# A change to a kernel

A Trainium2 kernel in raw Bass. Each change is traced through the code before it is run; then its result is given, and at the end why.

## The inputs

From the reference program:

~~~python
kernel_name = 'mk_seq_preln_d1_jaxref_r4_938cf9'
~~~

The reference program's inputs, by name, type and shape:

~~~text
L0_attn_hidden_states: float32 [8, 512, 512]
L0_attn_wq_a: float32 [384, 512]
L0_attn_q_norm_w: float32 [384]
L0_attn_wq_b: float32 [3072, 384]
L0_attn_wkv_a: float32 [192, 512]
L0_attn_kv_norm_w: float32 [128]
L0_attn_wkv_b: float32 [4096, 128]
L0_attn_wo: float32 [512, 2048]
L0_ffn_gate_w: float32 [512, 1536]
L0_ffn_up_w: float32 [512, 1536]
L0_ffn_down_w: float32 [1536, 512]
L0_ffn_gate_scale: float32 [1536]
L0_ffn_up_scale: float32 [1536]
L0_ffn_down_scale: float32 [512]
~~~

## The kernel

This version passes the check below. Parts that the changes do not touch are left out, as marked.

~~~python
from contextlib import ExitStack
import concourse.bass as bass
import numpy as np
from concourse import mybir
F32 = mybir.dt.float32
F16 = mybir.dt.float16
F8 = mybir.dt.float8e4
I32 = mybir.dt.int32
U16 = mybir.dt.uint16
ALU = mybir.AluOpType
ACT = mybir.ActivationFunctionType
AX_X = mybir.AxisListType.X
P = 128
B, S, H = 8, 512, 512
NH = 16
# ... lines 16 to 19 left out
NT = S // P
NK = H // P
# ... lines 22 to 24 left out
EPS_LN = 1e-5
# ... lines 26 to 43 left out
N_VO_SETUP = 2
def chunk_of(i):
    return i - 1 if 1 <= i <= NC_HEADS else None
def ffn_chunk(c):
    if c == 0:
        return NC_HEADS
# ... lines 50 to 56 stand in the diff
HB = H // 2
N_BLK = 7
W_B11, W_B21, W_T1, W_T2, W_T3, W_T4, W_B22 = range(N_BLK)
N_EARLY = 4
X_E1, X_O1, X_O2, X_S3, X_S1, X_S2, X_S4 = range(N_BLK)
EARLY = [(X_E1, W_B11, 0, True), (X_O1, W_B21, 2, True), (X_S1, W_T1, 1, True), (X_S2, W_T2, 0, False)]
# ... lines 63 to 70 left out
RSQRT_OPS = 9
RMS_N = RSQRT_OPS
def build(nc, x, w_a, w_pe, w_nope, w_k, w_v, w_o, norm_cols, kv_norm_row, w_ffn,
          gate_scale, up_scale, down_scale, ident_d, cos_d, sin_d, out):
    ctx = ExitStack()
    with ctx:
        def sb(name, shape, dt):
            return ctx.enter_context(nc.sbuf_tensor(name, shape, dt))
        def sem(name):
            return ctx.enter_context(nc.semaphore(name))
# ... lines 81 to 83 left out
        WVO = sb("WVO", [P, NH, 2, H], F16)
# ... lines 85 to 93 left out
        bn = sb("bn", [P, NT, 6], F32)
        mv = sb("mv", [P, NT, 2], F32)
# ... lines 96 to 98 left out
        rs_t = sb("rs_t", [P, 8], F32)
# ... lines 100 to 108 left out
        row_sum = sb("row_sum", [P, NT], F32)
        row_sq = sb("row_sq", [P, NT], F32)
        ARENA_B = 109056
        arena = sb("arena", [P, ARENA_B // 4], F32)
        def carve(at, dt, *shape):
            size = {F32: 4, F16: 2, F8: 1, U16: 2}[dt]
            n = int(np.prod(shape))
            assert at % 4 == 0 and n * size % 4 == 0 and at + n * size <= ARENA_B, (at, shape)
# ... lines 117 to 133 left out
        XN2 = carve(o_pbuf, F32, NT, H)
        TH = carve(o_pbuf, F32, 2, S)
        GT = carve(o_pbuf + 4096, F32, 2, S)
        YT = carve(o_pbuf, F32, NT, H)
        FT = carve(o_pbuf + 8192, F32, 2, S)
        FU = carve(o_pbuf + 12288, F16, 4, 2, S)
        DSC = carve(o_pbuf + 20480, F32, H)
        o_misc = take(6656)
        CT = carve(o_misc + 4608, F16, 2, S)
# ... lines 143 to 175 left out
        XR = carve(o_xr, F32, NT, H)
        XN = carve(o_xn, F32, NT, H)
        XT1 = carve(o_xn, F16, 2, NT, NK, P)
        STG = carve(o_xt, F16, 2, NT, H)
        STG_FIRST = WFF[:, 3 * NK * FF - 2 * NT * H:].rearrange("p (a t h) -> p a t h", a=2, t=NT)
        assert at[0] <= ARENA_B, at[0]
# ... lines 182 to 187 left out
        assert 8 * n_blk == 2 * N_DUO * 2 * H
# ... lines 189 to 198 left out
        o_gk = (3 * NK * FF - 2 * NT * H) // 2
        g_k = wff32[:, o_gk:o_gk + NH * KL].rearrange("p (h n) -> p h n", h=NH)
        g_kn = carve(o_qpe + 1024 + 4 * NH * KL, F32, KL)
        o_gv = (3 * NK * FF - 2 * NT * H) // 2 - NH * KL
# ... lines 203 to 206 left out
        f_b16 = [carve(o_misc + 2 * FC * i, F16, FC) for i in range(2)]
        f_clip = carve(o_misc + 4 * FC, F16, FC)
        def f_set(c):
            return c % 2 + (2 if c >= NC_HEADS else 0)
        bank = [ctx.enter_context(nc.psum_tensor(f"bank{i}", [P, 512], F32)) for i in range(4, 8)]
        SC = ctx.enter_context(nc.psum_tensor("scores", [P, 4, 512], F32))
        BQ, BC, BO, BT = bank
        OBANK = tuple(v[:, :] for v in (BO, BT, BC, BO))
        OBANK_END = tuple(v[:, :] for v in (BO, BT, BC, BQ))
        LAST_OUT = (SC[:, 2], SC[:, 3], BQ[:, :], BC[:, :])
        VBANK_END = ((BQ[:, :], BC[:, :]), (SC[:, 0], SC[:, 1]))
        RBANK = (BO[:, :], BT[:, :])
        SETUP_KBANK = (BQ, BT, BC, BO)
        KBANK = (SC[:, 0], SC[:, 1], SC[:, 3], BO)
        QBANK = (BQ, BQ, SC[:, 2], BT)
        VBANK_LAST = (BQ, BC)
        VBANK_LATE = (BQ, SC[:, 2])
        DBANK = (BO, BT, BC)
        def order_of_duo(b, j):
            return b * (NH * NT) + 8 * j + (NT if j == N_DUO - 1 else 0)
        def order_of_head(b, h):
            return b * (NH * NT) + (8 * (N_DUO - 1) if h == NH - 2 else (NH - 1) * NT)
# ... lines 229 to 240 left out
        def any_bank(n):
            return SC[:, n, :] if n < 4 else bank[n - 4][:, :]
        s = {n: sem(n) for n in (
# ... lines 244 to 246 left out
            "ln_chain", "set_chain", "rms_chain", "k_chain",
# ... lines 248 to 250 left out
            "lat", "qap", "qah", "qal", "mxr", "shift",
            "sp", "ex", "ph", "pl", "den", "rden", "ctp", "cth", "ctl", "outp", "outr",
            "gu", "th", "gt", "ft", "fh", "fl", "dn", "yt", "yo", "yv",
            "sq", "t_plain", "t_sum", "t_hi", "t_lo", "t_out", "dsn", "rdn", "nm", "nm3", "x_hi", "x_sum", "x_lo", "w_early", "w_late",
# ... lines 255 to 262 left out
        class Chain:
            def __init__(self, eng, name, base):
                self.eng, self.sem, self.base, self.n = eng, s[name], base, 0
            def add(self, ins):
                self.n += 1
                ins.then_inc(self.sem, 1)
            def wait(self):
                self.eng.wait_ge(self.sem, self.base + self.n)
            def link(self, ins):
                self.add(ins)
                self.wait()
        def tile(t):
            return slice(t * P, (t + 1) * P)
        def mul3(pe, dst, ls, rs, first, last):
            pe.matmul(dst, lhsT=ls(0), rhs=rs(0), start=first, stop=False)
            pe.matmul(dst, lhsT=ls(0), rhs=rs(1), start=False, stop=False)
            return pe.matmul(dst, lhsT=ls(1), rhs=rs(0), start=False, stop=last)
        def latent_banks(setup):
            q = [BO] + [SC[:, t] for t in range(1, NT)] if setup else list(QBANK)
            return {"q": q, "k": list(SETUP_KBANK) if setup else list(KBANK)}
        def latents_order(setup):
            return [(w, t) for w in "qk" for t in range(NT)] if setup else LATENTS
        def GBANK(c):
            return BO if c == 1 else BQ
        def UBANK(c):
            return BT if c == 1 else BC
# ... lines 289 to 309 left out
        def ab_step(m):
            hq, j = m // NQ, m % NQ
            dst = (BQ, BC, BT)[m][:, :] if m < N_AB_FIRST else SC[:, m % 3, :]
# ... lines 313 to 318 left out
        def _(sp):
# ... lines 320 to 346 left out
            def prob_rows_hi(g, par, half):
                two = slice(2 * half, 2 * half + 2)
                sp.wait_ge(s["ph"], NT * g + 2 * half + 2)
# ... lines 350 to 352 left out
            def prob_rows_lo(g, par, half):
                two = slice(2 * half, 2 * half + 2)
                sp.wait_ge(s["pl"], 2 * g + half + 1)
# ... lines 356 to 416 left out
            def query_rows(a, half):
                two = slice(2 * half, 2 * half + 2)
                for p, made in enumerate(("qsh", "qsl")):
                    sp.wait_ge(s[made], a * NT + 2 * half + 2)
# ... lines 421 to 442 left out
            def early_blocks(b, j):
                if j == 0:
                    sp.wait_ge(s["t_out"], 16 * N_DUO)
                    sp.wait_ge(s["outp"], b * (NH * NT))
                else:
                    sp.wait_ge(s["outp"], order_of_duo(b, j - 1) + N_EARLY)
                sp.dma_start(WB[:, :, 0:N_EARLY], w_duo[j, :, :, 0:N_EARLY]).then_inc(s["w_early"], 16)
            def late_blocks(b, j):
                if j > 0:
                    sp.wait_ge(s["outp"], order_of_duo(b, j - 1) + 8)
                sp.dma_start(WB[:, :, N_EARLY:], w_duo[j, :, :, N_EARLY:]).then_inc(s["w_late"], 16)
            def batch(b, last, first=False, plain=False, ahead=True):
                base = b * NH
                stg = STG_FIRST if first else STG
                for i in range(NH):
# ... lines 458 to 475 left out
                    if i == (0 if plain else 1) and not first:
                        sp.wait_ge(s["stored"], b * (16 * NT))
                        sp.dma_start(XR, xb[bass.ds(b, 1)].rearrange("a p t d -> (a p) t d")).then_inc(s["ld_res"], 16)
# ... lines 479 to 492 left out
                sp.dma_start(DSC, down_scale.rearrange("(a d) -> a d", a=1).broadcast_to((P, H))).then_inc(s["ld_dsc"], 16)
# ... lines 494 to 516 left out
                for t in range(NT):
# ... lines 518 to 521 left out
                    sp.dma_start(ob[bass.ds(b, 1), :, t].rearrange("a p d -> (a p) d"), XR[:, t]).then_inc(s["stored"], 16)
# ... lines 523 to 533 left out
            sp.dma_start(XR, x[0].rearrange("(t p) d -> p t d", p=P)).then_inc(s["ld_res"], 16)
# ... lines 535 to 549 left out
        def _(pe):
            def absorbed_weights(m):
# ... lines 552 to 554 left out
                if m < N_AB_FIRST:
                    pe.wait_ge(s["lat"], NT + (1, 3, 3)[m])
                elif m < 2 * N_AB_FIRST:
                    pe.wait_ge(s["lat"], m % 3 + 1)
# ... lines 559 to 568 left out
            def output_weights(h):
                if h == 0:
                    pe.wait_ge(s["ld_v"], 16)
                if h == NH - 1:
                    pe.wait_ge(s["outr"], (h - 2) * NT)
                elif h > 1:
                    pe.wait_ge(s["outr"], (h - 2) * NT + 2)
# ... lines 576 to 583 left out
            def latent(which, t, setup=False):
                xt = (lambda p, k: XT[:, p, k, tile(t)]) if setup else (lambda p, k: XT1[:, p, t, k, :])
                c0, c1 = (0, QL) if which == "q" else (QL, NA)
                dst = latent_banks(setup)[which][t][:, 0:c1 - c0]
                for k in range(NK):
                    m = mul3(pe, dst, lambda p: xt(p, k), lambda p: WA[:, p, k, c0:c1], k == 0, k == NK - 1)
                m.then_inc(s["qkv"], 1)
# ... lines 591 to 603 left out
            def setup_latents():
# ... lines 605 to 609 left out
                for t in range(NT):
                    if t == NT - 1:
                        pe.wait_ge(s["lat"], 1)
# ... lines 613 to 657 left out
            def scores(b, pair, par):
# ... lines 659 to 661 left out
                for t in range(NT):
                    if b >= B_PLAIN and 0 < pair * 2 + par < NH - 1:
                        pe.wait_ge(s["ex"], g * NT + (t - NT + 1))
                    elif not (isinstance(pair, int) and pair == 0 and par == 0):
                        pe.wait_ge(s["ph"], g * NT + (t - NT + 1))
                    elif isinstance(b, int) and b == 0:
# ... lines 668 to 671 left out
                    pe.matmul(SC[:, t, :], lhsT=Q1[rows, par, tile(t)], rhs=KB[rows, :], start=True, stop=False)
                for t in range(NT):
                    dst = SC[:, t, :]
                    pe.matmul(dst, lhsT=Q1[:, par, tile(t)], rhs=KA[:, :], start=False, stop=False)
                    mul3(pe, dst, lambda p: QA[:, par, p, tile(t)], lambda p: KT[:, p, :], False, True).then_inc(s["sp"], 1)
            def values(b, pair, par, dst=BC):
                g, n = b * NH + pair * 2 + par, b * N_CT + pair * 2 + par
                if b >= B_PLAIN and dst is BC:
# ... lines 680 to 682 left out
                    if h >= 3:
                        pe.wait_ge(s["outr"], order_of_duo(b, (h - 3) // 2) + (2 if h % 2 else 8))
                    else:
                        pe.wait_ge(s["outr"], b * (NH * NT))
                elif not (isinstance(g, int) and g == 0 or dst is BQ):
                    pe.wait_ge(s["outr"], g * NT)
# ... lines 689 to 707 left out
            def last_values(b, half):
                late = b >= B_PLAIN
                values_by_halves(b, 1, VBANK_LATE if late else VBANK_LAST, (
                    (s["outr"], order_of_duo(b, N_DUO - 1)) if late else (s["ctl"], b * N_CT + NH - 1),
                    (s["ph"], (b * NH + NH - 1) * NT + 3) if late else (s["outr"], (b * NH + NH - 2) * NT + 3)), (half,))
            def end_project_out(b, k, half):
# ... lines 714 to 717 left out
                for t in (2 * half, 2 * half + 1):
                    if k == 0:
                        pe.wait_ge(s["outr"], order_of_head(b, h) + (t - 2 if t < 3 else 0))
                    elif half:
                        pe.wait_ge(s["outr"], order_of_duo(b, N_DUO - 1) + (0 if t == 2 else 8))
                    mul3(pe, (OBANK_END, LAST_OUT)[k][t], lambda p: CT[:, p, tile(t)], lambda p: WVO[:, h, p, :], True,
                         True).then_inc(s["outp"], 1)
            def end_of_attention(b):
                final = NH // 2 - 1
                scores(b, final, 0)
                values(b, final - 1, 0)
                duo_early(b, N_DUO - 2, last=True)
                scores(b, final, 1)
                values(b, final - 1, 1)
                ph = (b * NH + NH - 1) * NT
                values_by_halves(b, 0, (BQ[:, :], BQ[:, :]), ((s["outr"], order_of_duo(b, N_DUO - 2) + 2),))
                duo_late(b, N_DUO - 2)
                last = ((s["ph"], ph + 1), (s["ph"], ph + 2))
# ... lines 736 to 739 left out
                pe.wait_ge(s["ph"], ph + NT)
                end_project_out(b, 1, 0)
                duo_late(b, N_DUO - 1, last=True)
                values_by_halves(b, 1, VBANK_END[1], last, (1,))
                end_project_out(b, 1, 1)
            def project_out(b, pair, par):
# ... lines 746 to 748 left out
                else:
                    w = lambda p: WVO.rearrange("p h a n -> p (h a n)")[:, bass.ds(h * (2 * H) + p * H, H)]
                final = isinstance(h, int) and h == NH - 1
                n = b * N_CT + h + 1
                for t in range(NT):
                    if t == 0:
                        pe.wait_ge(s["cth"], n)
                        pe.wait_ge(s["ctl"], n)
                    if t == 2 and final:
                        pe.wait_ge(s["cth"], n + 1)
                        pe.wait_ge(s["ctl"], n + 1)
                    if b >= B_PLAIN and (t < 3 or final):
                        pe.wait_ge(s["outr"], order_of_head(b, h) + (t - 2 if t < 3 else 1))
                    elif b < B_PLAIN and t == 3:
                        pe.wait_ge(s["outr"], g * NT + 1)
                    mul3(pe, (OBANK_END if b >= B_PLAIN and not final else OBANK)[t], lambda p: CT[:, p, tile(t)], w, True, True).then_inc(s["outp"], 1)
            def duo_product(j, x, w, bank, start):
                for t in range(2):
                    dst = bank[:, t * HB:(t + 1) * HB]
                    for m, (p, q) in enumerate(((0, 0), (0, 1), (1, 0))):
                        r = pe.matmul(dst, lhsT=XP[j % 2][:, p, x, tile(t)], rhs=WB[:, q, w, :],
                                      start=(start and t == 0 and m == 0), stop=(m == 2), skip_group_check=True)
                return r
            def duo_early(b, j, parts=range(N_EARLY), last=False):
                n, base = (b - B_PLAIN) * N_DUO + j + 1, order_of_duo(b, j)
                for k, (x, w, bk, start) in enumerate(EARLY):
                    if k not in parts:
                        continue
                    if k == 0:
                        pe.wait_ge(s["w_early"], 16 * n)
                        pe.wait_ge(s["ctl"], b * N_CT + 2 * j + 2)
                        pe.wait_ge(s["outr"], base - (3 if j == N_DUO - 1 else 0))
# ... lines 781 to 784 left out
                    elif x == X_O1:
                        pe.wait_ge(s["cth"], b * N_CT + min(2 * j + 3, 2 * N_DUO))
                        pe.wait_ge(s["ctl"], b * N_CT + min(2 * j + 3, 2 * N_DUO))
                        pe.wait_ge(s["outr"], base - (1 if j == N_DUO - 1 else 0))
                    if x == X_S2:
                        pe.wait_ge(s["outr"], base + 1)
                    duo_product(j, x, w, BQ if x == X_O1 and last else DBANK[bk], start).then_inc(s["outp"], 1)
            def duo_late(b, j, last=False):
                n, base = (b - B_PLAIN) * N_DUO + j + 1, order_of_duo(b, j)
                pe.wait_ge(s["w_late"], 16 * n)
                if not last:
                    pe.wait_ge(s["outr"], base + 4)
                for x, w, bk, start in (LATE[1:] + LATE[:1]) if last else LATE:
                    if last:
                        pe.wait_ge(s["outr"], base + (4 if x == X_S3 else 3))
                    if x == X_O2:
                        pe.wait_ge(s["cth"], b * N_CT + min(2 * j + 4, 2 * N_DUO))
                        pe.wait_ge(s["ctl"], b * N_CT + min(2 * j + 4, 2 * N_DUO))
                    duo_product(j, x, w, DBANK[bk], start).then_inc(s["outp"], 2 if x == X_S3 else 1)
            def duo_step(b, i):
# ... lines 805 to 814 left out
                elif i >= 5:
                    duo_late(b, (i - 5) // 2)
# ... lines 817 to 830 left out
            def attention(b, last, first):
# ... lines 832 to 851 left out
                elif first:
# ... lines 853 to 861 left out
                final = NH // 2 - 1
                if first:
                    output_weights(NH - 2)
                scores(b, final, 0)
                if first:
                    output_weights(NH - 1)
                if b >= B_PLAIN:
                    values(b, final - 1, 0)
                    duo_early(b, N_DUO - 2, (0,))
                else:
                    values(b, final - 1, 1)
                lat = (b + 1) * (2 * NT)
                pe.wait_ge(s["xt1"], (b + 1) * 64)
                pe.wait_ge(s["qal"], base + NH)
                latent("q", 0)
                if b >= B_PLAIN:
                    duo_early(b, N_DUO - 2, (1, 2, 3))
                scores(b, final, 1)
                if first:
                    pe.wait_ge(s["w_lo"], N_W + NH)
                if b >= B_PLAIN:
                    values(b, final - 1, 1)
                else:
                    project_out(b, final - 1, 1)
                pe.wait_ge(s["lat"], lat + 1)
                values(b, final, 0, BQ)
                if b >= B_PLAIN:
                    duo_late(b, N_DUO - 2)
                ph = (base + NH - 1) * NT
                pe.wait_ge(s["ph"], ph + 1)
                latent("k", 0)
                pe.wait_ge(s["ph"], ph + 2)
                latent("k", 1)
                project_out(b, final, 0)
                if b >= B_PLAIN:
# ... lines 897 to 912 stand in the diff
                u = b + 1
                def rounded(n):
                    if first:
                        pe.wait_ge(s["f_free"], n)
                def first_gates(half, chunks):
                    rounded(2)
                    c0, c1 = 2 * half * P, 2 * half * P + 2 * P
                    for p, made in enumerate(("xth", "xtl")):
                        pe.wait_ge(s[made], u * NT + c1 // P)
                        for c in chunks:
                            if last and half == 0 and p == 0:
                                pe.wait_ge(s["outr"], B * NH * NT - (2 if c else 0))
# ... lines 925 to 941 left out
                def down(c):
# ... lines 943 to 945 left out
                    for t in range(NT):
                        for p in range(2):
                            m = pe.matmul(SC[:, t, :], lhsT=FU[:, c % 4, p, tile(t)], rhs=WD[:, c, :],
# ... lines 949 to 953 left out
                def downs_by_tile(order):
                    for c, t in order:
# ... lines 956 to 958 left out
                        for p in range(2):
                            m = pe.matmul(SC[:, t, :], lhsT=FU[:, c % 4, p, tile(t)], rhs=WD[:, c, :], start=False,
# ... lines 961 to 966 left out
                if last:
                    pe.wait_ge(s["ph"], B * NH * NT)
                    pe.wait_ge(s["outr"], order_of_duo(b, N_DUO - 1) + 7)
                    keep_warm(4, SC[:, 2])
                    for t in range(2):
                        x_transposes(u, t, XN2)
                    keep_warm(3, SC[:, 3])
                    first_gates(0, (1, 0))
                    keep_warm(6, SC[:, 0])
                    for t in range(2, NT):
                        x_transposes(u, t, XN2)
                    keep_warm(3, SC[:, 0])
                    first_gates(1, (0, 1))
                else:
                    for t in range(NT):
# ... lines 982 to 988 stand in the diff
                for c in range(1, NF):
                    if c == 1 and not last:
                        pe.wait_ge(s["lat"], (b + 1) * (2 * NT) + 2 * NT)
                    if c > 1 or not last:
                        gate_up(c)
                    if last and c == NF - 2:
                        downs_by_tile(FIRST_DOWNS)
                    elif c >= 2 and not (last and c == NF - 1):
# ... lines 997 to 1022 left out
        def _(act):
# ... lines 1024 to 1061 left out
            def x_hi(u, tiles=range(NT)):
                for t in tiles:
                    act.wait_ge(s["xtp"], u * NT + t + 1)
                    act.activation(XT[:, 0, :, tile(t)], SC[:, t, :].rearrange("p (k n) -> p k n", k=NK), ACT.Copy,
                                   scale=XS).then_inc(s["xth"], 1)
            def latent(a, i, setup=False):
                which, t = latents_order(setup)[i]
                n, raw = (QL, QN[:, t, :]) if which == "q" else (KL, KRAW[:, t, :])
                src = latent_banks(setup)[which][t]
                act.wait_ge(s["qkv"], a * (2 * NT) + (i + 1))
                if not (setup and i == 0):
                    act.wait_ge(s["ssq"], a * (2 * NT) + i)
                col = 0 if which == "q" else 1
                act.activation(JUNK[:, 0:n], src[:, 0:n], ACT.Square, scale=float(PROJ / np.sqrt(n)),
                               accum_out=ss[:, t, col:col + 1]).then_inc(s["ssq"], 1)
                act.activation(raw, src[:, 0:QL if which == "q" else KL + DR], ACT.Copy).then_inc(s["lat"], 1)
# ... lines 1078 to 1128 left out
            def probs(g, par, first, landed=None, context_of=None):
                for t in range(NT):
# ... lines 1131 to 1133 left out
                    if not first and t % 2 == 0:
                        act.wait_ge(s["pl"], 2 * g - 1 + t // 2)
# ... lines 1136 to 1139 left out
                    act.activation(PH[:, par, t, :], SC[:, t, :], ACT.Exp, scale=EXP_SCALE,
                                   bias=shift[:, t:t + 1]).then_inc(s["ph"], 1)
            def probs_divided(b, i):
                g, par, n = b * NH + i, i % 2, (b - B_PLAIN) * (2 * N_DUO) + i
                for t in range(NT):
                    act.wait_ge(s["shift"], NT * g + t + 1)
                    if i > 1 and t % 2 == 0:
                        act.wait_ge(s["pl"], 2 * (b * NH + exps_free(i)) + 1 + t // 2)
# ... lines 1148 to 1151 left out
                for t in range(NT):
# ... lines 1153 to 1157 left out
                    if t == NT - 1 or t == NT - 2 and i < N_TWO:
                        act.wait_ge(s["nm3"], by_pool(b, i, t))
                        act.activation(PH[:, par, t, :], exps(i)[:, t, :], ACT.Copy).then_inc(s["ph"], 1)
                    else:
                        act.activation(PH[:, par, t, :], exps(i)[:, t, :], ACT.Copy,
                                       scale=rden_duo[:, par, t:t + 1]).then_inc(s["ph"], 1)
# ... lines 1164 to 1176 left out
            def sum_hi(j):
                act.wait_ge(s["t_sum"], 10 * (j + 1))
                act.wait_ge(s["outp"], (NH + 2 * j + 2) * NT)
# ... lines 1180 to 1182 left out
            def context_hi(b, i):
                j = i // 2
                act.wait_ge(s["cth"], b * N_CT + i + 1)
                if i % 2 == 0:
                    act.wait_ge(s["outp"], b * (NH * NT) + max(0, 8 * j - 8))
                    act.activation(XP[j % 2][:, 0, X_E1], BC[:, 0:HB], ACT.Copy, scale=1.0 / NS).then_inc(s["x_hi"], 1)
                else:
                    x = slice(X_O1, X_O2 + 1)
                    act.activation(XP[j % 2][:, 0, x], BC[:, :].rearrange("p (m n) -> p m n", m=2), ACT.Copy,
                                   scale=1.0 / NS).then_inc(s["x_hi"], 1)
            def context_half_hi(b, half):
# ... lines 1194 to 1196 left out
                act.wait_ge(s["outp"], order_of_head(b, NH - 2) + 2 + 2 * half)
                act.activation(CT[:, 0, cols], VBANK_END[1][half][:, cols], ACT.Copy, scale=CS).then_inc(s["cth"], 1)
            def squares(b, t, made):
                if t == 0:
                    act.wait_ge(s["pl"], (b + 1) * 2 * NH)
                act.wait_ge(s["outr"], made)
                act.activation(XN2[:, t, :], XR[:, t, :], ACT.Square, scale=-float(H), bias=row_sum[:, t:t + 1],
                               accum_out=row_sq[:, t:t + 1]).then_inc(s["sq"], 1)
            def next_rows_hi(b, t):
                act.wait_ge(s["x32"], b * NT + t + 1)
                if t == 0:
                    act.wait_ge(s["qpel"], (b + 1) * N_ROT)
                    act.wait_ge(s["pl"], 2 * (b * NH + STG_STEPS[0]))
# ... lines 1210 to 1212 left out
            def attention(b, last, first, plain):
# ... lines 1214 to 1228 left out
                elif plain:
# ... lines 1230 to 1242 left out
                elif plain:
# ... lines 1244 to 1255 left out
                for k in range(2):
# ... lines 1257 to 1269 left out
                    if not last:
                        latent(b + 1, k)
# ... lines 1272 to 1274 left out
                elif plain:
                    sum_hi(N_DUO - 1)
                if last:
                    made = order_of_duo(b, N_DUO - 1)
                    context_half_hi(b, 0)
                    context_half_hi(b, 1)
                    squares(b, 0, made + 6)
                    squares(b, 1, made + 7)
                    x_hi(b + 1, (0, 1))
                    squares(b, 2, made + 11)
# ... lines 1285 to 1295 stand in the diff
                x_hi(b + 1, (2, 3))
                latent(b + 1, 2 * NT - 1)
            def ffn(b, last, first):
                def tanh(c):
                    par = c % 2
                    act.wait_ge(s["gu"], 2 * (b * NF + c) + 1)
# ... lines 1302 to 1344 left out
            for i in range(3):
                latent(0, i, True)
# ... lines 1347 to 1349 left out
            for i in range(3, 6):
                latent(0, i, True)
            queries_hi(0, 0)
            queries_hi(0, 1)
            latent(0, 6, True)
            queries_hi(0, 2)
            queries_hi(0, 3)
            latent(0, 7, True)
# ... lines 1358 to 1367 left out
        def _(dve):
            def split_lo(dst, src, scale, hi):
                return dve.scalar_tensor_tensor(out=dst, in0=src, scalar=scale, in1=hi, op0=ALU.mult, op1=ALU.subtract)
# ... lines 1371 to 1390 left out
            def rsqrt(ch, v, n, eps, ops=range(RSQRT_OPS), at=0, out=None, scale=1.0, of=None):
                ve, y, t, u = rs_v[:, at:at + n], rs_y[:, at:at + n], rs_t[:, at:at + n], rs_u[:, at:at + n]
                as_v = (lambda a: a.rearrange("p (a b) -> p a b", a=v.shape[1])) if len(v.shape) == 3 else lambda a: a
                third = float(np.sqrt(0.375 * scale))
                for k in ops:
                    if k == 0 and of is not None:
                        ch.link(dve.tensor_scalar(as_v(ve), v, of, eps, ALU.mult, ALU.add))
                    elif k == 0:
                        ch.link(dve.tensor_scalar(as_v(ve), v, eps, None, ALU.add))
                    elif k == 1:
                        ch.link(dve.tensor_scalar(y.bitcast(I32), ve.bitcast(I32), -0.5, float(RSQRT_MAGIC), ALU.mult,
                                                  ALU.add))
                    elif k in (2, 6):
                        ch.link(dve.tensor_tensor(t, y, y, ALU.mult))
                    elif k == 3:
                        ch.link(dve.scalar_tensor_tensor(out=t, in0=t, scalar=third, in1=ve, op0=ALU.mult, op1=ALU.mult))
                    elif k == 4:
                        ch.link(dve.scalar_tensor_tensor(out=u, in0=t, scalar=-1.25 * scale / third, in1=t, op0=ALU.add,
                                                         op1=ALU.mult))
                    elif k == 5:
                        ch.link(dve.scalar_tensor_tensor(out=y, in0=u, scalar=1.875 * scale, in1=y, op0=ALU.add,
                                                         op1=ALU.mult))
                    elif k == 7:
                        ch.link(dve.scalar_tensor_tensor(out=t, in0=t, scalar=-0.5 / scale ** 2, in1=ve, op0=ALU.mult,
                                                         op1=ALU.mult))
                    else:
                        ch.link(dve.scalar_tensor_tensor(out=y if out is None else out, in0=as_v(t) if out is not None else t,
                                                         scalar=1.5, in1=as_v(y) if out is not None else y, op0=ALU.add,
                                                         op1=ALU.mult))
            LN_N = 9 + RSQRT_OPS
            LN2_N = 1 + RSQRT_OPS
            assert LN_N == 18
            def setup_stats():
                ch = Chain(dve, "ln_chain", 0)
# ... lines 1425 to 1427 left out
                ch.wait()
# ... lines 1429 to 1431 left out
                ch.wait()
                rsqrt(ch, mv[:, :, 1], NT, EPS_LN)
                assert ch.n == LN_N
            def layer_norm(dst, src, tiles=range(NT)):
                for t in tiles:
                    dve.tensor_scalar(dst[:, t, :], src[:, t, :], mv[:, t, 0:1], rs_y[:, t:t + 1], ALU.subtract,
                                      ALU.mult).then_inc(s["xn"], 1)
# ... lines 1439 to 1444 left out
            def next_norm(b, part):
                done = (0, 2, 4, 9, 15)[part]
                ch = Chain(dve, "ln1_chain", b * LN1_N + done)
                if part < 2:
# ... lines 1449 to 1451 left out
                    ch.wait()
                elif part == 2:
# ... lines 1454 to 1456 left out
                    ch.wait()
# ... lines 1458 to 1461 left out
            def next_rows(b, t):
                if t == 0:
                    dve.wait_ge(s["ln1_chain"], (b + 1) * LN1_N)
                dve.tensor_scalar(XN[:, t, :], XN[:, t, :], mv[:, t, 0:1], rs_x[:, t:t + 1], ALU.subtract,
                                  ALU.mult).then_inc(s["x32"], 1)
            def latents_norm(a, part):
# ... lines 1468 to 1470 left out
                ch = Chain(dve, "rms_chain", (a - 1) * RMS_N + first)
                rsqrt(ch, ss[:, :, :], 2 * NT, EPS_RMS, range(first, end), out=rs_s[:, :, :], scale=QS * PROJ)
                if end == RSQRT_OPS:
                    assert first + ch.n == RMS_N
                    dve.wait_ge(s["lat"], (a + 1) * 2 * NT)
            def setup_roots(col, first=0, end=RSQRT_OPS):
                if first == 0:
                    dve.wait_ge(s["ssq"], (col + 1) * NT)
                ch = Chain(dve, "set_chain", col * RMS_N + first)
                rsqrt(ch, ss[:, :, col], NT, EPS_RMS, range(first, end), at=col * NT, out=rs_s[:, :, col],
                      scale=QS * PROJ)
                if end == RSQRT_OPS:
                    dve.wait_ge(s["lat"], (col + 1) * NT)
# ... lines 1484 to 1516 left out
            def setup_queries_and_keys():
# ... lines 1518 to 1527 left out
                rot_products(0, 0, SC[:, 0, :])
                rot_products(0, 1, SC[:, 1, :])
                rot_products(0, 2, SC[:, 2, :])
# ... lines 1531 to 1534 left out
                rot_products(0, 3, SC[:, 3, :])
# ... lines 1536 to 1544 left out
            def maxima(g):
                for t in range(NT):
                    dve.wait_ge(s["sp"], NT * g + t + 1)
                    dve.tensor_reduce(mx[:, t:t + 1], SC[:, t, :], AX_X, ALU.max).then_inc(s["mxr"], 1)
                    dve.wait_ge(s["mxr"], NT * g + t + 1)
                    dve.tensor_scalar(shift[:, t:t + 1], mx[:, t:t + 1], -EXP_SCALE, LN_BOOST, ALU.mult,
                                      ALU.add).then_inc(s["shift"], 1)
            def sums_of_head(g, par, to=rden):
                dve.wait_ge(s["ex"], NT * g + NT)
                dve.tensor_scalar(dsum[:], esum[:, par, :], KS * VS * CS, None, ALU.mult).then_inc(s["den"], 1)
# ... lines 1555 to 1559 left out
            def context(n, cols, src=BC, hi=True):
                if hi:
                    dve.wait_ge(s["ctp"], n + 1)
                    dve.tensor_scalar(CT[:, 0, cols], src[:, cols], CS, None, ALU.mult).then_inc(s["cth"], 1)
                dve.wait_ge(s["cth"], n + 1)
                split_lo(CT[:, 1, cols], src[:, cols], CS, CT[:, 0, cols]).then_inc(s["ctl"], 1)
            def add_out(g, t, banks=OBANK, by=rden, sums=None):
                done = g * NT if g < B_PLAIN * NH else order_of_head(g // NH, g % NH)
                if t == 0:
                    dve.wait_ge(s["rden"], sums_done(g))
                    if g >= B_PLAIN * NH:
                        dve.wait_ge(s["outr"], done)
                dve.wait_ge(s["outp"], done + t + 1)
                dve.scalar_tensor_tensor(out=XR[:, t, :], in0=banks[t], scalar=by[:, t:t + 1],
                                         in1=XR[:, t, :], op0=ALU.mult, op1=ALU.add, accum_out=sums).then_inc(s["outr"], 1)
            def reciprocals(b, i, halves=range(2)):
                g, par = b * NH + i, i % 2
                for half in halves:
                    two = slice(2 * half, 2 * half + 2)
                    dve.wait_ge(s["ex"], NT * g + 2 * half + 2)
                    for t in (2 * half, 2 * half + 1):
                        dve.tensor_scalar(dsum_duo[:, par, t:t + 1], esum[:, par, t:t + 1], 1.0 / NS, None,
                                          ALU.mult).then_inc(s["dsn"], 1)
                    dve.wait_ge(s["dsn"], ((b - B_PLAIN) * (2 * N_DUO) + i) * 4 + 2 * half + 2)
                    dve.reciprocal(rden_duo[:, par, two], dsum_duo[:, par, two]).then_inc(s["rdn"], 1)
            def context_rows(b, i):
# ... lines 1586 to 1593 left out
                dve.tensor_scalar(x, BC[:, :].rearrange("p (m n) -> p m n", m=2), 1.0 / NS, None,
                                  ALU.mult).then_inc(s["cth"], 1)
            def context_lo(b, i):
                j, par = i // 2, i % 2
                dve.wait_ge(s["x_hi"], (b - B_PLAIN) * 2 * N_DUO + i + 1)
                if par:
                    x = slice(X_O1, X_O2 + 1)
                    split_lo(XP[j % 2][:, 1, x], BC[:, :].rearrange("p (m n) -> p m n", m=2), 1.0 / NS,
                             XP[j % 2][:, 0, x]).then_inc(s["ctl"], 1)
                else:
                    split_lo(XP[j % 2][:, 1, X_E1], BC[:, 0:HB], 1.0 / NS, XP[j % 2][:, 0, X_E1]).then_inc(s["ctl"], 1)
            def add_block(b, j, k, bank=None):
                base = order_of_duo(b, j)
                if j == 0 and k == 0:
                    dve.wait_ge(s["ld_res"], b * 16 + 16)
                dve.wait_ge(s["outp"], base + k + 1)
                if k == 0:
                    dve.wait_ge(s["outr"], base)
                if k in (1, 7):
                    dve.wait_ge(s["outr"], base + (1 if k == 1 else 5))
                add_to(k, DBANK[ADDS[k][0]] if bank is None else bank)
            def add_to(k, bank):
                _, i, n = ADDS[k]
                to = XR[:, 2 * i:2 * i + 2, n * HB:(n + 1) * HB]
# ... lines 1618 to 1624 stand in the diff
                for k in ks:
                    add_block(b, j, k)
            def duo_step(b, i):
                g = b * NH + i
                maxima(g)
                reciprocals(b, i, (0,))
# ... lines 1631 to 1637 left out
                if i >= 4 and i % 2 == 0:
                    duo_adds(b, (i - 4) // 2, (0,))
                if i == 5:
                    duo_adds(b, 0, (2, 3))
                if i >= 2:
                    context_lo(b, i - 2)
                if i >= 4 and i % 2 == 0:
                    duo_adds(b, (i - 4) // 2, (1,) if i == 4 else (1, 2, 3))
                elif i >= 5:
                    duo_adds(b, (i - 5) // 2, (4, 5, 6, 7))
            def head_step(i, b, par, ahead=True, chunk=None, part=None, weights=False, rot=None):
# ... lines 1649 to 1662 left out
                for t in range(NT):
                    add_out(g - 1, t)
# ... lines 1665 to 1671 left out
            def attention(b, last, first):
# ... lines 1673 to 1688 left out
                elif b < B_PLAIN:
# ... lines 1690 to 1701 left out
                        duo_step(b, i)
                        continue
                    head_step(i, b, i % 2, chunk=chunk_of(i) if first else None, part=part,
                              weights=first, rot=N_ROT - 1 if first and i == 2 else None)
                    if not first and 7 <= i < 7 + NT:
                        next_rows(b, i - 7)
# ... lines 1708 to 1714 stand in the diff
                        dve.wait_ge(s["rden"], sums_done(g))
                    dve.wait_ge(s["outp"], d + (5, 6, 11, 12)[t])
                    dve.wait_ge(s["outr"], d + (5, 5, 10, 10)[t])
                    dve.scalar_tensor_tensor(out=XR[:, t, :], in0=LAST_OUT[t], scalar=rden_end[:, t:t + 1],
                                             in1=XR[:, t, :], op0=ALU.mult, op1=ALU.add,
                                             accum_out=row_sum[:, t:t + 1]).then_inc(s["outr"], 1)
                def norm(half):
                    two = (2 * half, 2 * half + 1)
# ... lines 1723 to 1729 stand in the diff
                maxima(g - 1)
                qa_lo(g, 1)
                context_rows(b, NH - 4)
                add_block(b, N_DUO - 2, 0)
                add_block(b, N_DUO - 2, 1, BQ)
                context_lo(b, NH - 4)
                duo_adds(b, N_DUO - 2, (2, 3))
# ... lines 1737 to 1743 left out
                duo_adds(b, N_DUO - 2, (4, 5, 6, 7))
                for t in range(NT):
                    add_out(g - 1, t, OBANK_END)
                duo_adds(b, N_DUO - 1, (0,))
                context(n + 1, cols[0], VBANK_END[1][0], False)
                duo_adds(b, N_DUO - 1, (1, 2, 3))
# ... lines 1750 to 1764 left out
            def last_of_attention(b, first):
# ... lines 1766 to 1769 left out
                if b >= B_PLAIN:
                    qa_lo(g, 1)
                    context_rows(b, NH - 4)
                    duo_adds(b, N_DUO - 2, (0,))
                    context_lo(b, NH - 4)
                    duo_adds(b, N_DUO - 2, (1, 2, 3))
# ... lines 1776 to 1787 left out
                else:
                    for t in range(NT):
                        add_out(g - 2, t)
# ... lines 1791 to 1795 left out
                if b >= B_PLAIN:
                    duo_adds(b, N_DUO - 2, (4, 5, 6, 7))
                for t in range(NT):
                    add_out(g - 1, t, OBANK if b < B_PLAIN else OBANK_END)
                sums_of_head(g, 1)
                if first:
                    round_chunk(chunk_of(NH - 1))
                half_context = lambda half: context(n + half, slice(2 * half * P, 2 * half * P + 2 * P),
                                                    (VBANK_LAST if b < B_PLAIN else VBANK_LATE)[half])
# ... lines 1805 to 1824 stand in the diff
                def tile_step(c):
                    n, par = b * NF + c, c % 2
                    dve.wait_ge(s["th"], n + 1)
                    dve.scalar_tensor_tensor(out=GT[:, par, :], in0=TH[:, par, :], scalar=1.0, in1=GBANK(c)[:, :],
                                             op0=ALU.add, op1=ALU.mult).then_inc(s["gt"], 1)
                    dve.wait_ge(s["gt"], n + 1)
# ... lines 1831 to 1833 left out
                    dve.scalar_tensor_tensor(out=FT[:, par, :], in0=UBANK(c)[:, :], scalar=usc[:, c:c + 1],
                                             in1=GT[:, par, :], op0=ALU.mult, op1=ALU.mult).then_inc(s["ft"], 1)
                for c in range(NF):
                    made = ffn_made(c) if first else None
                    chunk = ffn_chunk(c) if first else None
                    if made is not None:
                        clip_chunk(made)
                    if chunk is not None and c != 2:
                        round_chunk(chunk)
                    if made is not None:
                        join_chunk(made)
# ... lines 1845 to 1872 left out
                for t in range(NT):
                    dve.wait_ge(s["dn"], b * (NF - 1 + NT) + NF - 1 + t + 1)
                    dve.scalar_tensor_tensor(out=YT[:, t], in0=SC[:, t, :], scalar=1.0 / FS, in1=DSC, op0=ALU.mult,
                                             op1=ALU.mult).then_inc(s["yt"], 1)
                    if last and t >= 2:
                        dve.wait_ge(s["yt"], b * NT + t + 1)
                        dve.tensor_tensor(XR[:, t, :], XR[:, t, :], YT[:, t], ALU.add).then_inc(s["yv"], 1)
# ... lines 1880 to 1891 left out
            cc = Chain(dve, "c_cols", 0)
            cc.add(dve.tensor_scalar(ncol[:, 0:NQ], ncol[:, 0:NQ], WS, None, ALU.mult))
            cc.add(dve.tensor_scalar(ncol[:, NQ:NQ + 1], ncol[:, NQ:NQ + 1], VS, None, ALU.mult))
# ... lines 1895 to 1898 left out
            cc.add(dve.scalar_tensor_tensor(out=usc[:], in0=usc[:], scalar=FS / (2 * XS * XS), in1=gsc[:],
                                            op0=ALU.mult, op1=ALU.mult))
            cc.wait()
            cc.link(dve.tensor_scalar(gsc[:], gsc[:], 0.5 / XS, None, ALU.mult))
# ... lines 1903 to 1908 left out
        def _(pool):
# ... lines 1910 to 1917 left out
            def keys_rotate(a):
                pool.wait_ge(s["lat"], (a + 1) * 2 * NT)
                kc = Chain(pool, "k_chain", a * 6)
# ... lines 1921 to 1924 left out
                kc.wait()
# ... lines 1926 to 1928 left out
                kc.wait()
# ... lines 1930 to 1935 left out
            def head(g, par, halves=range(2)):
                for half in halves:
                    two = slice(2 * half, 2 * half + 2)
                    pool.wait_ge(s["ex"], NT * g + 2 * half + 2)
                    pool.wait_ge(s["ph"], NT * g + 2 * half + 2)
                    pool.tensor_tensor(PL[:, par, two, :], P32[:, two, :], PH[:, par, two, :],
                                       ALU.subtract).then_inc(s["pl"], 1)
# ... lines 1943 to 1952 left out
            def next_norm(b, t, stg):
# ... lines 1954 to 1957 left out
                pool.tensor_scalar(XN[:, t, :], XN[:, t, :], mv[:, t, 0:1], rs_x[:, t:t + 1], ALU.subtract,
                                   ALU.mult).then_inc(s["x32"], 1)
# ... lines 1960 to 1997 left out
            def head_divided(b, i):
# ... lines 1999 to 2001 left out
                for t in (NT - 2, NT - 1) if i < N_TWO else (NT - 1,):
                    pool.tensor_tensor(exps(i)[:, t, :], exps(i)[:, t, :], rden_duo[:, par, t:t + 1].broadcast_to((P, S)),
                                       ALU.mult).then_inc(s["nm3"], 1)
# ... lines 2005 to 2008 left out
                for half in range(2):
# ... lines 2010 to 2013 left out
                    pool.wait_ge(s["ph"], NT * g + 2 * half + 2)
                    pool.tensor_tensor(PL[:, par, two, :], exps(i)[:, two, :], PH[:, par, two, :],
                                       ALU.subtract).then_inc(s["pl"], 1)
# ... lines 2017 to 2049 left out
            def context_sums_rest(b, j):
                k = (b - B_PLAIN) * (5 * N_DUO) + 5 * j
                pool.wait_ge(s["outp"], b * (NH * NT) + max(0, 8 * j - 8))
# ... lines 2053 to 2093 left out
            def ffn(b, last, first):
# ... lines 2095 to 2107 left out
                for t in range(2 if last else NT):
                    pool.wait_ge(s["yt"], b * NT + t + 1)
                    pool.tensor_tensor(XR[:, t, :], XR[:, t, :], YT[:, t], ALU.add).then_inc(s["yo"], 1)
# ... lines 2111 to 2114 left out
            pool.tensor_tensor(g_k, g_k, g_kn.unsqueeze(1).broadcast_to((P, NH, KL)), ALU.mult).then_inc(s["k_scaled"], 1)
# ... lines 2116 to 2146 left out
    def add(name, a):
        a = np.ascontiguousarray(a)
        arrays[name] = a
        args.append(nc.dram_tensor(name, a.shape, mybir.dt.from_np(a.dtype), kind="ExternalInput").ap())
# ... lines 2151 to 2175 left out
~~~

## The check

Each version is built for the chip and then run in the instruction-level simulator with its race detector on. The run must end, and the outputs must be finite and agree with the reference within bounds. A version can fail by a data race, a semaphore race, a deadlock, NaN or inf, wrong values, a read of memory that it has not written, or a refusal by the build. The simulator fills memory that was never written with NaN and refuses most reads of bytes that still belong to an earlier tile.

## Change 1, to the kernel above

~~~diff
--- before.py
+++ after.py
@@ -50,7 +50,7 @@
     return NC_HEADS + c - 1 if 2 <= c <= NC_FF - NC_HEADS else None
 def ffn_made(c):
     return ffn_chunk(c - 1) if c >= 1 else NC_HEADS - 1
-LATENTS = [("q", 0), ("k", 0), ("k", 1), ("k", 2), ("q", 1), ("q", 2), ("q", 3), ("k", 3)]
+LATENTS = [("q", 0), ("k", 0), ("k", 1), ("q", 1), ("q", 2), ("k", 2), ("q", 3), ("k", 3)]
 N_CT = NH + 1
 B_PLAIN = 2
 N_DUO = NH // 2 - 1
@@ -897,16 +897,16 @@
                     duo_early(b, N_DUO - 1)
                 else:
                     last_values(b, 0)
-                pe.wait_ge(s["ph"], ph + 4)
-                latent("k", 2)
                 if b >= B_PLAIN:
                     last_values(b, 0)
-                    duo_late(b, N_DUO - 1)
+                    duo_late(b, N_DUO - 1, last=True)
                 last_values(b, 1)
                 project_out(b, final, 1)
                 latent("q", 1)
                 pe.wait_ge(s["ph"], ph + 3)
                 latent("q", 2)
+                pe.wait_ge(s["ph"], ph + 4)
+                latent("k", 2)
                 pe.wait_ge(s["outr"], ph + 2)
                 latent("q", 3)
             def ffn(b, last, first):
@@ -982,7 +982,7 @@
                         if t == 2:
                             pe.wait_ge(s["outr"], (b + 1) * (NH * NT))
                             latent("k", 3)
-                        pe.wait_ge(s["lat"], (b + 1) * (2 * NT) + (2, 3, 6, 6)[t])
+                        pe.wait_ge(s["lat"], (b + 1) * (2 * NT) + (2, 3, 5, 6)[t])
                         x_transposes(u, t, XN2)
                     first_gates(0, (0,))
                     first_gates(1, (0,))
@@ -1285,11 +1285,7 @@
                     squares(b, 3, made + 12)
                     x_hi(b + 1, (2, 3))
                     return
-                latent(b + 1, 2)
-                latent(b + 1, 3)
-                for t in range(NT):
-                    squares(b, t, (b * NH + NH - 1) * NT + t + 1)
-                for i in range(4, 2 * NT - 2):
+                for i in range(2, 2 * NT - 2):
                     latent(b + 1, i)
                 x_hi(b + 1, (0, 1))
                 latent(b + 1, 2 * NT - 2)
@@ -1618,7 +1614,9 @@
                 dve.scalar_tensor_tensor(out=to, in0=bank[:, :].rearrange("p (t n) -> p t n", t=2),
                                          scalar=1.0 / (KS * VS), in1=to, op0=ALU.mult, op1=ALU.add).then_inc(s["outr"], 1)
             def add_last(b, k, done):
-                dve.wait_ge(s["outp"], order_of_duo(b, N_DUO - 1) + (10 if k in (4, 5) else k + 1))
+                add_late(b, k, 10 if k in (4, 5) else k + 1, done)
+            def add_late(b, k, made, done):
+                dve.wait_ge(s["outp"], order_of_duo(b, N_DUO - 1) + made)
                 dve.wait_ge(s["outr"], order_of_duo(b, N_DUO - 1) + done)
                 add_to(k, DBANK[ADDS[k][0]])
             def duo_adds(b, j, ks):
@@ -1708,7 +1706,7 @@
             def end_of_attention(b):
                 g, u, n = b * NH + NH - 1, b + 1, b * N_CT + NH - 1
                 cols = [slice(2 * half * P, 2 * half * P + 2 * P) for half in range(2)]
-                ch = Chain(dve, "ln_chain", LN_N + b * LN2_N)
+                ch = Chain(dve, "ln_chain", u * LN_N)
                 d = order_of_duo(b, N_DUO - 1)
                 def residual(t):
                     if t == 0:
@@ -1723,7 +1721,7 @@
                     pair = slice(two[0], two[1] + 1)
                     dve.wait_ge(s["outr"], d + (7, 12)[half])
                     ch.add(dve.tensor_scalar(mv[:, pair, 0], row_sum[:, pair], 1.0 / H, None, ALU.mult))
-                    dve.wait_ge(s["sq"], b * NT + 2 * half + 2)
+                    dve.wait_ge(s["sq"], 2 * half + 2)
                     ch.wait()
                     rsqrt(ch, row_sq[:, pair], 2, EPS_LN, at=two[0], of=1.0 / H ** 3)
                     layer_norm(XN2, XR, two)
@@ -1805,20 +1803,27 @@
                 if b >= B_PLAIN:
                     duo_adds(b, N_DUO - 1, (0, 1, 2, 3))
                     half_context(0)
-                    duo_adds(b, N_DUO - 1, (4, 5, 6, 7))
+                    for k, done in ((6, 4), (7, 4), (4, 6), (5, 4)):
+                        add_late(b, k, 8 if k in (4, 5) else k - 1, done)
                     half_context(1)
                 else:
                     half_context(0)
                     half_context(1)
-                ch = Chain(dve, "ln_chain", LN_N + b * LN2_N)
+                ch = Chain(dve, "ln_chain", u * LN_N)
+                add_out(g, 0)
                 for t in range(NT):
-                    add_out(g, t, sums=row_sum[:, t:t + 1])
-                dve.wait_ge(s["outr"], g * NT + NT)
-                ch.add(dve.tensor_scalar(mv[:, :, 0], row_sum[:], 1.0 / H, None, ALU.mult))
-                dve.wait_ge(s["sq"], (b + 1) * NT)
+                    if t < NT - 1:
+                        add_out(g, t + 1)
+                    dve.wait_ge(s["outr"], g * NT + t + 1)
+                    ch.add(dve.bn_stats(bn[:, t, :], XR[:, t, :]))
                 ch.wait()
-                rsqrt(ch, row_sq[:], NT, EPS_LN, of=1.0 / H ** 3)
-                assert ch.n == LN2_N
+                ch.add(dve.memset(rs_t[:, 0:NT], 0.0))
+                for t in range(NT):
+                    ch.add(dve.bn_aggr(mv[:, t, :], bn[:, t, :]))
+                ch.wait()
+                rsqrt(ch, mv[:, :, 1], NT, EPS_LN)
+                assert ch.n == LN_N
+                dve.wait_ge(s["pl"], (b + 1) * 2 * NH)
                 layer_norm(XN2, XR)
                 x_lo(u)
             def ffn(b, last, first):
~~~

### Trace

1. The hunks in order.
- LATENTS is reordered to q0, k0, k1, q1, q2, k2, q3, k3 (banks from QBANK and KBANK, semaphores `qkv`, `lat`, `ssq`).
- PE tail of `attention`: `latent("k", 2)` moves after `latent("q", 2)`; `duo_late(b, N_DUO - 1)` gains `last=True`.
- PE ffn: the `lat` thresholds become (2, 3, 5, 6).
- ACT: the `squares` calls for non-last batches go; latents 2..5 run in one loop.
- DVE: new `add_late`; `add_last` calls it.
- `end_of_attention`: chain base `u * LN_N`, `sq` threshold `2 * half + 2`.
- `last_of_attention`: late adds run 6, 7, 4, 5; statistics go to `bn_stats`/`bn_aggr`, with a memset of `rs_t` and a `pl` wait.

2. Does the issue order on PE match LATENTS? The tail issues q0, k0, k1, q1, q2, k2, q3, and the ffn issues k3 at t == 2. That equals the new list. ACT runs indices 0, 1, then 2..5, then 6, then 7. The pairing of `qkv` count and bank holds.

3. Banks of the moved latents. k2 goes to SC[:, 3], behind `pe.wait_ge(s["ph"], ph + 4)`. q1 goes to BQ, whose half-0 context was read before `ctl` n, which `project_out` awaits. q2 goes to SC[:, 2]; for b >= 2 that is VBANK_LATE[1], read before `ctl` n+1, awaited at t == 2 of the same `project_out`. q3 goes to BT behind `outr` ph + 2, the count after `add_out(g, 1)`. Each has its guard.

4. Thresholds (2, 3, 5, 6). `x_hi` reads SC[:, t, :], so the transpose of tile t needs bank t drained. SC0 held k0 (lat 2), SC1 k1 (lat 3), SC2 q2 (now fifth), SC3 k2 (now sixth). All four agree. Does t = 3 deadlock? It needs index 5, which ACT issues before `x_hi(b + 1, (0, 1))`; no cycle.

5. Removed squares. The waits that went with them: `pl` (b + 1) * 2 * NH at t = 0, and `outr` per tile. The `pl` wait returns on DVE directly before `layer_norm(XN2, XR)`, and the `outr` waits return before each `bn_stats`. `sq` now counts only in the last batch: after half 0 it is 2, after half 1 it is 4, which is `2 * half + 2`.

6. Chain count. 4 bn_stats + 1 memset + 4 bn_aggr = 9, plus RSQRT_OPS 9 = 18 = LN_N, so the assert holds. Setup leaves 18, batch b adds 18, and the base is (b + 1) * 18; for the last batch b = 7 it is 144. All three uses agree. `bn` [P, NT, 6] and `mv` [P, NT, 2] are DVE operands in SBUF, written before they are read with `ch.wait()` between. The memset on `rs_t` comes before `rsqrt` step 2 rewrites it, with a wait between.

7. `duo_late(..., last=True)`. It iterates `LATE[1:] + LATE[:1]`. LATE itself is left out, but the counts show X_S3 first in it: S3 increments `outp` by 2, and the ordinary adds 4 and 5 wait on base + 5 and base + 6. So in the new order the two other products raise `outp` to base + 5 and base + 6, and S3 raises it to base + 8. `add_late` waits `k - 1`: 5 for k = 6, 6 for k = 7, and 8 for k = 4, 5. The producer counts match.

8. XR ordering among the adds. In the old order k = 7 waited on base + 5, that is on add 4. Now k = 4 runs after k = 7 with done = 6, which covers the reversed pair. The others wait for base + 4, all of adds 0..3. No lost update is visible.

9. Which banks do the late adds read, and who writes them next? EARLY puts E1 and S2 in DBANK[0] = BO, O1 in DBANK[2] = BC, S1 in DBANK[1] = BT. The bank of S3 is in the left-out LATE. Its wait settles it: `4 if x == X_S3 else 3`. S3 alone needs the fourth add, k = 3, the one that reads BO; the other two need only adds 0..2 (BO, BC, BT). S3 therefore writes BO, and adds 4 and 5 read BO.

10. The next writer of BO is `project_out(b, final, 1)`. Here h = NH - 1 = 15, so `final` is true and the bank list is OBANK = (BO, BT, BC, BO). For b >= 2 its wait is `pe.wait_ge(s["outr"], order_of_head(b, h) + (t - 2 if t < 3 else 1))`. order_of_head(b, 15) = 64b + 60. The last duo, j = 6, has base 64b + 48 + 4 = 64b + 52. So t = 0 waits for `outr` 64b + 58 = base + 6, t = 1 for base + 7, t = 2 for base + 8.

11. Before the change, base + 6 meant adds 0..5 had finished, so both reads of BO were over; add 6 then freed one bank at base + 7 and add 7 the other at base + 8. Now the fifth and sixth increments come from k = 6 and k = 7. At base + 6 neither k = 4 nor k = 5 has read BO. Moreover k = 4 itself waits for `outr` base + 6, the same value that releases tile 0 on PE.

12. Does another wait on PE close it? Tile 0 also waits for `cth` and `ctl` n = 17b + 16. That is the increment of `half_context(0)`, issued on DVE before the four late adds. `ctl` n + 1, from `half_context(1)` after them, is awaited only at t == 2. Between S3 and `project_out` stands `last_values(b, 1)`; its visible wait, for half 1, is `ph`, not tied to adds 4 or 5, and `values_by_halves` itself is left out. S3 precedes tile 0 in PE order, but its `outp` only starts the adds.

13. The consequence for b = 2, the first batch with duos: DVE reads BO in k = 4 and k = 5 while PE may write BO with `start=True`. The Trainium skill on PSUM says that a TensorE write and a VectorE read of one bank and quadrant together are a collision. Even without overlap in time, the overwrite of U3 before the reads is unordered.

14. Remaining place: BT at t = 1 waits for base + 7 and BC at t = 2 for base + 8, while their readers 6 and 7 are now earlier. Those are safe. The final batch uses `end_project_out` with LAST_OUT and OBANK_END and does not take this path.

15. Weighing: latents, thresholds, chains and `sq` hold. The reordered adds leave tile 0 of the last projection with a stale `outr` threshold, so PE's write of BO is unordered with DVE's reads in adds 4 and 5, on every batch from 2 that is not the last. The forecast is that the race detector reports this first; wrong values would be the secondary effect.

Verdict before the run: it fails with a data race (chance of passing: 5 in 100).

### Result

The version failed with a data race.

~~~text
PsumBankConflict: PSUM bank conflict (core 0): PE WRITE(bank6) and the earlier DVE READ(bank6) both use PSUM bank 2, partitions 0-31, and nothing orders them: the earlier instruction is DVE instruction #1300 and engine PE is only synchronized with DVE instructions through #1299.
Prior Instruction I-21771 : DVE TensorScalarPtr wait:S[outr]>=186 out=[dt.float32@arena_set+20096:[[27264, 128], [512, 2], [1, 256]]] in=[dt.float32@bank6_set:[[512, 128], [1, 512]], 0.00006103515625, dt.float32@arena_set+20096:[[27264, 128], [512, 2], [1, 256]]] op0=AluOpType.mult reverse0=False op1=AluOpType.add reverse1=False apply_transpose=False is_tensor_scalar_addr=False is_scalar_tensor_tensor=True is_tensor_tensor_scan=False negate_second_output=False  update:S[outr]++1
Current Instruction I-6541 :  PE Matmult wait:S[outr]>=186 out=[dt.float32@bank6_set:[[512, 128], [1, 512]]] in=[dt.float16@WVO_set+15360:[[16384, 128], [1, 512]], dt.float16@arena_set+14592:[[54528, 128], [1, 128]]] start_tensor_calc=True stop_tensor_calc=False tile_size=(128, 128) tile_position=(0, 0) 
~~~

## Trying a fix

Step 11 found this fault. Here b = 2, base is 180: `bank6` is BO, the matmul's `outr` 186 is tile 0's base + 6, and DVE #1300, likely k = 4, also waits for 186. The final projection's tile 0 must await both BO reads: base + 8.

~~~diff
--- before.py
+++ after.py
@@ -759,5 +759,5 @@
                         pe.wait_ge(s["ctl"], n + 1)
                     if b >= B_PLAIN and (t < 3 or final):
-                        pe.wait_ge(s["outr"], order_of_head(b, h) + (t - 2 if t < 3 else 1))
+                        pe.wait_ge(s["outr"], order_of_head(b, h) + (int(t == 3) if final else t - 2))
                     elif b < B_PLAIN and t == 3:
                         pe.wait_ge(s["outr"], g * NT + 1)
~~~

For the final head, tiles 0 to 2 now wait for base + 8, after all four late adds; tile 3 keeps its wait for the first output add. Head 14 keeps its thresholds, since its duo still adds in the order 4 to 7. No cycle arises: S3 and `last_values(b, 1)` precede tile 0 on PE, and the adds need only S3. A fault in the last batch or a left-out line may still show. Chance of passing: 86 in 100.

The patched version passed the check.

The pass shows that base + 8 is late enough for tile 0; that base + 7 would be too early rests on BO for add 5, which stands in left-out lines. The patched version was not run on a chip. The patch cures the fault. Tiles 1 and 2 follow tile 0 on PE in any case, so their own new thresholds add no order. The forecast's "the adds need only S3" is wrong: adds 6 and 7 wait for `outp` base + 5 and base + 6, before S3. The two products that raise it there also precede tile 0 on PE, so there is still no cycle.

## Why change 1 failed

What protected tile 0 before the change was the order of the adds: 4 and 5 ran first, so the sixth `outr` increment proved them done. The unchanged threshold in `project_out` relied on that.

The deciding rule, in the message and in the Trainium skill's PSUM page: a TensorE write and a VectorE read of one bank and quadrant must be ordered. A chip could be harmed: where the two accesses overlap, the skill reports a collision error with wrong read data, and an early write also destroys the sums (not run).

The trace in hindsight. The forecast was right, and by the real cause. Steps 10 and 11 decided it, and both hold. The name U3 in step 13 stands nowhere in the printed code; the S3 product is meant. Step 9 inferred S3's bank from its wait because LATE is left out; the message shows a BO read behind add 4's threshold, while BO for add 5 stays likely. Step 14's BT and BC for adds 6 and 7 were also inferred; in the patched version tiles 1 and 2 follow all eight adds, so they no longer depend on it. The trace named no second fault, and the patched version, which keeps the rest of the change, showed none in the check.

To carry over. When instructions that raise one counting semaphore are reordered, recompute for every wait on that count which accesses it now proves finished, including waits in unchanged code on another engine.
